# A change to a kernel

A Trainium2 kernel in raw Bass. Each change is traced through the code before it is run; then its result is given, and at the end why.

## The kernel

This version passes the check below. Parts that the changes do not touch are left out, as marked.

~~~python
from contextlib import ExitStack
import numpy as np
import concourse.bass as bass
from concourse import mybir
F32 = mybir.dt.float32
F32R = mybir.dt.float32r
I32 = mybir.dt.int32
BF16 = mybir.dt.bfloat16
ALU = mybir.AluOpType
ACT = mybir.ActivationFunctionType
P = 128
L = 256
E = 512
S = 25088
H = 16
D = E // H
# ... lines 17 to 20 left out
HG = P // D
# ... lines 22 to 26 left out
HS = CH // 2
# ... lines 28 to 30 left out
def f32(ap):
    return ap.bitcast(F32)
class Chain:
    def __init__(self, engine, sem):
        self.engine, self.sem, self.n = engine, sem, 0
# ... lines 36 to 40 left out
        self.engine.wait_ge(self.sem, n)
class Layernorm:
    def __init__(self, nc, dve, x, xn, stats, mv, chain, var_ready, sd_ready, done, xn_ready):
        self.nc, self.dve, self.x, self.xn, self.stats, self.mv = nc, dve, x, xn, stats, mv
        self.chain, self.var_ready, self.sd_ready, self.done, self.xn_ready = chain, var_ready, sd_ready, done, xn_ready
    def moments(self, a):
        nc, mv = self.nc, self.mv
        self.chain.wait(self.chain.add(nc.vector.bn_stats(self.stats[:, a, :], self.x[:, a, :])))
        self.chain.wait(self.chain.add(nc.vector.bn_aggr(mv[:, a, 0:2], self.stats[:, a, :])))
        nc.vector.tensor_scalar_add(mv[:, a, 2:3], mv[:, a, 1:2], EPS).then_inc(self.var_ready, 1)
    def normalised(self, a):
        nc, mv = self.nc, self.mv
        self.dve.wait_ge(self.sd_ready, self.done + a + 1)
        self.chain.wait(self.chain.add(nc.vector.reciprocal(mv[:, a, 3:4], mv[:, a, 2:3])))
        nc.vector.tensor_scalar(self.xn[:, a, :], self.x[:, a, :], mv[:, a, 0:1], mv[:, a, 3:4],
                                ALU.subtract, ALU.mult).then_inc(self.xn_ready, 1)
def roots(nc, act, mv, var_ready, sd_ready, done):
    for a in range(LT):
        act.wait_ge(var_ready, done + a + 1)
        nc.scalar.activation(mv[:, a, 2:3], mv[:, a, 2:3], ACT.Sqrt).then_inc(sd_ready, 1)
def table(nc, keep, function):
    one = keep["one"]
    keep["tables"] += 1
    nc.scalar.activation(one[:, keep["tables"]:keep["tables"] + 1], one[:, 0:1], function)
def keep_clock(nc, keep, to, n):
    zeros = keep["zeros"]
    for _ in range(n):
        nc.tensor.matmul(to, zeros[:, 0:P], zeros[:], start=True, stop=True, skip_group_check=True)
def cross_attention(nc, x, ctxT, wqT, wkT, wvT, woT, wqk, wv, bv, wo, w_all, biases, keep):
    ident, x1, qst, next_weights = keep["ident"], keep["x1"], keep["rows"][0], keep["weights"][1]
    with ExitStack() as stack:
        def sb(name, shape, dt=F32):
            return stack.enter_context(nc.sbuf_tensor(name, shape, dt))
        def sem(name):
            return stack.enter_context(nc.semaphore(name))
        first_w = keep["weights"][0][:, :, :, :].rearrange("p a k n -> p (a k n)").rearrange(
            "p (i k h n) -> p i k h n", i=8, k=2, h=2)
        def gap(name, floats):
            sb(name, [P, floats])
        gap("before_x_combos", 64)
        xc = sb("x_combos", [P, 7, 2, 2, HS], F32R)
        gap("before_more_weights", 16)
        more_w = sb("more_weights", [P, 7, 2, 2, HE], F32R)
        wk, wv_c = [first_w[:, i] for i in range(7)], [more_w[:, i] for i in range(7)]
        raw, tmp = sb("ctx_raw", [P, KE, CH]), sb("x_sum", [P, 2, HS])
        gap("before_k_stack", 48)
        kst, kst_f32 = keep["two_types"](stack, "k_stack", [P, 2, 2, HG, 2, HS])
        parts_r, parts = keep["two_types"](stack, "parts", [P, 4, 2, HS])
        kc, vt = parts[:, 0:3], parts[:, 3]
        kr_hi, kr_lo = sb("k_rows_hi", [P, 2, 2, HS], F32R), sb("k_rows_lo", [P, 2, 2, HS], F32R)
        v_r, v = keep["two_types"](stack, "v", [P, 2, TC, E])
        probs = sb("probs", [P, RING_U, HG * L])
        stats, mv = sb("ln_stats", [P, LT, 6]), sb("ln_mv", [P, LT, 4])
        zeros = keep["zeros"]
        piece, bias, bits = next_weights[:, 3, 2:4, :].bitcast(I32), tmp[:].rearrange("p k n -> p (k n)"), keep["bits"]
        oT, wo_sb = v[:, 0, 0:2, :].rearrange("p a n -> p (a n)").rearrange("p (g l) -> p g l", g=G), raw
        def as_rows(ap):
            return ap.rearrange("p a b -> p (a b)").rearrange("p (k n) -> p k n", k=KE)
        wk_raw, wv_raw = as_rows(probs[:, 0:2, :]), as_rows(probs[:, 2:4, :])
        wq_raw = as_rows(probs[:, 6:8, :])
        x_sb = probs[:, 4, :].rearrange("p (a n) -> p a n", a=LT)
        xn = probs[:, 5, :].rearrange("p (a n) -> p a n", a=LT)
        spare = kst_f32[:, 1, :, :, :, :].rearrange("p i j r n -> p (i j r n)")
        wk_sum = spare[:, 0:2048].rearrange("p (i k n) -> p i k n", i=4, k=2)
        xnT = spare[:, 2048:3072].rearrange("p (k l) -> p k l", k=KE)
        wv_sum = probs[:, 4:6, :].rearrange("p a b -> p (a b)").rearrange("p (i k n) -> p i k n", i=4, k=2)
        qr_hi, qr_lo = (parts_r[:, 2 * b:2 * b + 2, :, :].rearrange("p a r n -> p (a r n)") for b in range(2))
        def as_groups(rows):
            return f32(rows).rearrange("p (g l) -> p g l", g=G)
        w21 = v_r[:, 1, :, :].rearrange("p a n -> p (a n)").rearrange("p (w k b n) -> p w k b n", w=2, k=2, b=2)
        sc = [stack.enter_context(nc.psum_tensor(f"sc{i}", [P, HG * L], F32)) for i in range(2)]
        kp = stack.enter_context(nc.psum_tensor("kp", [P, CH], F32))
        vp = stack.enter_context(nc.psum_tensor("vp", [P, E], F32))
        acc = stack.enter_context(nc.psum_tensor("acc", [P, G, L], F32))
        k2, v2 = (p[:].rearrange("p (r n) -> p r n", r=2) for p in (kp, vp))
        k0 = (k2, sc[0][:, 0:CH].rearrange("p (r n) -> p r n", r=2), k2, k2)
        x_loaded, wq_loaded, wo_loaded = sem("x_loaded"), sem("wq_loaded"), sem("wox_loaded")
        wv_loaded, ctx_loaded = sem("wv_loaded"), sem("ctx_loaded")
        wk_loaded, ctx0_loaded = [sem(f"wk_loaded{i}") for i in range(2)], [sem(f"ctx0_loaded{i}") for i in range(2)]
        ident_zero, const_ready, chain = sem("ident_zero"), sem("const_ready"), sem("dve_chain")
# ... lines 121 to 126 stand in the diff
        wk_summed, wv_summed = sem("wk_summed"), sem("wv_summed")
        wk_hi, wv_hi, wk_ready, wv_ready = sem("wk_hi"), sem("wv_hi"), sem("wk_ready"), sem("wv_ready")
        x_step, x_hi, x_ready = sem("x_step"), sem("x_hi"), sem("x_ready")
        k_made, kt_saved, k11_hi, k11_lo = sem("k_made"), sem("kt_saved"), sem("k11_hi"), sem("k11_lo")
        k_sum, k_hi, k_lo = sem("k_sum"), sem("k_hi"), sem("k_lo")
        hi_moved, lo_moved = [sem(f"hi_moved{q}") for q in range(4)], [sem(f"lo_moved{q}") for q in range(4)]
        hi_twice = [sem(f"hi_twice{q}") for q in range(4)]
        x0_hi, x0_ready = sem("x0_hi"), sem("x0_ready")
        k0_made, v0_made, v0_saved = sem("k0_made"), sem("v0_made"), sem("v0_saved")
        v_made, vt_saved, v11_saved, v_sum = sem("v_made"), sem("vt_saved"), sem("v11_saved"), sem("v_sum")
        scores_ready, probs_ready, probs_used = sem("scores_ready"), sem("probs_ready"), sem("probs_used")
        piece_loaded = [sem(f"piece_loaded{i}") for i in range(2)]
        piece_used = sem("piece_used")
        o_saved, o_projected, x1_ready = sem("o_saved"), sem("o_projected"), sem("x1_ready")
        block = stack.enter_context(nc.Block())
        x_rows = x[0].rearrange("(a p) n -> p a n", p=P)
        SCALE = float(D) ** -0.5
        MOVED = HG * 16
        def quarter(w, i, j):
            return w[:, 2 * j:2 * j + 2, HE * i:HE * (i + 1)]
        FIRST_W, COMBOS = ((0, 0), (0, 1), (1, 0), (1, 1)), (6, 3, 4, 7)
        def w_part(w, w_of, lower_left, s, n):
            if n <= 4:
                i, j = FIRST_W[n - 1]
                return quarter(w, i, j), (w_of[0], w_of[1], w21[:, lower_left], w_of[4])[n - 1]
            return s[:, n - 5], w_of[COMBOS[n - 5] - 1]
        X0 = ((0, 0, 1), (1, 0, 2), (0, 1, 6), (1, 1, 7))
        def x0_part(n):
            k, j, slot = X0[n - 1]
            return quarter(raw, j, k), xc[:, slot - 1]
        def x_source(r, i):
            b11, b12, b21, b22 = (quarter(r, j, k) for k in range(2) for j in range(2))
            return (b11, b21, tmp[:], b12, tmp[:], b11, b22)[i - 1]
        QUADRANT = ((0, 0), (1, 0), (1, 1), (0, 1))
        def v_at(par, q):
            i, j = QUADRANT[q]
            return v[:, par, 2 * j:2 * j + 2, HE * i:HE * (i + 1)]
        BY_HALF = [(t, g) for half, groups in enumerate(((0, 1, 2, 3), (2, 3, 0, 1))) for pair in (groups[:2], groups[2:])
                   for t in (2 * half, 2 * half + 1) for g in pair]
        GROUPS_DONE = (2, 3, 0, 1)
        N = TC * G
        PLACE = (4, 5, 2, 3, 6, 7, 8, 0, 1)
        def unit_of(par, n):
            return n + N * (1 - par)
        def place(par, n):
            return PLACE[unit_of(par, n) % RING_U]
        def weighed_of(par, n):
            u = unit_of(par, n)
            before = u - RING_U if u >= RING_U else max(w for w in range(2 * N) if w % RING_U == u) - 2 * N
            return before + 1 - N * (1 - par)
        SUMS = {3: ("t", 3), 4: ("t", 2), 5: ("t", 1), 6: (2, 2), 7: (3, 3)}
        K_PART = {"t": 0, 1: 0, 2: 2, 3: 1}
        LOOPED = (NC - 5) // 2 * 2
        assert LOOPED == UNITS and UNIT == TC * PIECE
        def chunks(engine, one):
            def flags(c):
                return c == 0, c + 1 < NC, c + 2 < NC, False
            one(0, 0, *flags(0))
            with engine.Fori(0, LOOPED // 2) as i:
                one(i * 2 + 1, 1, False, True, True, True)
                one(i * 2 + 2, 0, False, True, True, True)
            for c in range(LOOPED + 1, NC):
                one(c, c % 2, *flags(c))
        @block.sync
        def _(sp):
            for half in range(2):
                at = slice(2 * half, 2 * half + 2)
                sp.dma_start(wk_raw[:, at, :], wkT[:, at, :]).then_inc(wk_loaded[half], 16)
                sp.dma_start(raw[:, at, :], ctxT[0][:, at, :]).then_inc(ctx0_loaded[half], 16)
            sp.wait_ge(wk_loaded[0], 16)
            sp.dma_start(wv_raw, wvT).then_inc(wv_loaded, 16)
            sp.wait_ge(ctx0_loaded[0], 16)
            sp.dma_start(x_sb, x_rows).then_inc(x_loaded, 16)
            sp.wait_ge(wk_loaded[1], 16)
            sp.dma_start(wq_raw, wqT).then_inc(wq_loaded, 16)
            def stack_rows(m, q, free=False):
                i, half = QUADRANT[q]
                to, at = f32(kst[:, half, i, :, :, :]), q % 2
                if q == 0:
                    sp.wait_ge(k11_hi, m + 1)
                else:
                    sp.wait_ge(k_hi, m * 3 + q)
                for j in range(HG):
                    sp.dma_start(to[0:D, j, :, :], f32(kr_hi[D * j:D * (j + 1), at, :, :])).then_inc(hi_moved[q], 16)
                if q == 0:
                    sp.wait_ge(k11_lo, m + 1)
                else:
                    sp.wait_ge(k_lo, m * 3 + q)
                for j in range(HG):
                    sp.dma_start(to[D:2 * D, j, :, :], f32(kr_lo[D * j:D * (j + 1), at, :, :])).then_inc(lo_moved[q], 16)
                if q == 2 and free:
                    sp.wait_ge(scores_ready, m * (TC * G))
                sp.wait_ge(hi_moved[q], m * MOVED + MOVED)
                sp.dma_start(to[2 * D:3 * D], to[0:D]).then_inc(hi_twice[q], 16)
            def stack_queries():
                to = f32(qst[:, :, :, :])
                sp.wait_ge(q_hi, 1)
                for j in range(HG):
                    sp.dma_start(to[0:D, j, :, :], as_groups(qr_hi)[D * j:D * (j + 1)]).then_inc(q_stacked, 16)
                sp.wait_ge(q_lo, 1)
                for j in range(2):
                    sp.dma_start(to[2 * D:3 * D, j, :, :], as_groups(qr_lo)[D * j:D * (j + 1)]).then_inc(q_stacked, 16)
            stack_rows(0, 0)
            stack_rows(0, 1)
            sp.wait_ge(x0_ready, 4)
            sp.dma_start(raw[:], ctxT[1]).then_inc(ctx_loaded, 16)
            stack_queries()
            sp.wait_ge(wk_ready, 8)
            for q in range(2, 4):
                stack_rows(0, q)
            sp.dma_start(x1[:], x_rows).then_inc(x_loaded, 16)
            wn, bqk, bn = biases
            sp.dma_start(keep["wn"][:], wn).then_inc(keep["bias_loaded"], 16)
            sp.dma_start(keep["bqk"][:], bqk).then_inc(keep["bias_loaded"], 16)
            sp.dma_start(keep["bn"][:], bn).then_inc(keep["bias_loaded"], 16)
            def one(c, par, first, k_next, split_next, looped):
                m = c + 1
                if k_next:
                    for q in range(4):
                        stack_rows(m, q, True)
            chunks(sp, one)
            sp.wait_ge(x_ready, 7 * (NC - 1))
            sp.dma_start(wo_sb[:], woT).then_inc(wo_loaded, 16)
            sp.wait_ge(k_made, (NC - 1) * 7)
            sp.dma_start(next_weights[:, 0, :, :], wv).then_inc(keep["wv_loaded"], 16)
            sp.dma_start(next_weights[:, 1, :, :], wqk[:, :, 0:E]).then_inc(keep["wqk_loaded"], 16)
            sp.dma_start(next_weights[:, 2, :, :], wqk[:, :, E:2 * E]).then_inc(keep["wqk_loaded"], 16)
            sp.dma_start(next_weights[:, 3, :, :], wo).then_inc(keep["wo_loaded"], 16)
            sp.dma_start(bias, bv.partition_broadcast(P)).then_inc(bv_loaded, 16)
        @block.gpsimd
        def _(pool):
            nc.gpsimd.memset(keep["one"][:, 0:1], 1.0).then_inc(one_ready, 1)
            nc.gpsimd.memset(zeros[:], 0.0).then_inc(zeros_ready, 1)
            nc.gpsimd.memset(bits[:], 0).then_inc(piece_used, 1)
            nc.gpsimd.memset(ident[:], 0.0).then_inc(ident_zero, 1)
# ... lines 262 to 267 stand in the diff
            table(nc, keep, ACT.Sqrt)
            def queries_from(a):
                act.wait_ge(xnT_made, a + 1)
                nc.scalar.activation(xnT[:, :, a * P:(a + 1) * P], sc[1][:, a * E:(a + 1) * E].rearrange(
                    "p (k l) -> p k l", k=KE), ACT.Copy).then_inc(xnT_ready, 1)
            def sigmoid(c, par, n, at, first):
                t, g = at
                act.wait_ge(scores_ready, c * (TC * G) + (n + 1))
                if not first:
                    act.wait_ge(probs_used, c * N + weighed_of(par, n))
                elif n >= RING_U:
                    act.wait_ge(probs_used, weighed_of(par, n))
                elif t == 0:
                    act.wait_ge(wv_ready if g >= 2 else wk_ready, 8)
                nc.scalar.activation(probs[:, place(par, n), :], sc[g % 2][:], ACT.Sigmoid).then_inc(probs_ready, 1)
            def k_part(m):
                act.wait_ge(k_made, (m - 1) * 7 + 1)
                nc.scalar.activation(kc[:, 0, :, :], k2, ACT.Copy).then_inc(kt_saved, 1)
            def v_part(m):
                act.wait_ge(v_made, (m - 1) * 7 + 1)
                nc.scalar.activation(vt[:], v2, ACT.Copy).then_inc(vt_saved, 1)
            def k_first(m, first=False):
                act.wait_ge(k_made, (m - 1) * 7 + 2)
                if not first:
                    act.wait_ge(hi_moved[2], m * MOVED)
                nc.scalar.activation(kr_hi[:, 0, :, :], k2, ACT.Copy).then_inc(k11_hi, 1)
            def v_first(m, par):
                act.wait_ge(v_made, (m - 1) * 7 + 2)
                nc.scalar.activation(v_at(par, 0), v2, ACT.Copy).then_inc(v11_saved, 1)
            def wk_round(n):
                if n <= 4:
                    act.wait_ge(wk_loaded[FIRST_W[n - 1][1]], 16)
                else:
                    act.wait_ge(wk_summed, n - 4)
                source, to = w_part(wk_raw, wk, 0, wk_sum, n)
                nc.scalar.activation(to[:, :, 0, :], source, ACT.Copy).then_inc(wk_hi, 1)
            def wv_round(n):
                act.wait_ge(wv_loaded, 16)
                if n > 4:
                    act.wait_ge(wv_summed, n - 4)
                source, to = w_part(wv_raw, wv_c, 1, wv_sum, n)
                nc.scalar.activation(to[:, :, 0, :], source, ACT.Copy).then_inc(wv_hi, 1)
            def x0_round(n):
                act.wait_ge(ctx0_loaded[X0[n - 1][0]], 16)
                source, to = x0_part(n)
                nc.scalar.activation(to[:, :, 0, :], source, ACT.Copy).then_inc(x0_hi, 1)
            def k0_part(q):
                act.wait_ge(k0_made, q + 1)
                if q >= 2:
                    act.wait_ge(hi_moved[q - 2], MOVED)
                nc.scalar.activation(kr_hi[:, q % 2, :, :], k0[q], ACT.Copy).then_inc(k_hi if q else k11_hi, 1)
            def v0_part(q):
                act.wait_ge(v0_made, q + 1)
                nc.scalar.activation(v_at(0, q), v2, ACT.Copy).then_inc(v0_saved, 1)
            wk_round(1)
            x0_round(1)
            wk_round(2)
            x0_round(2)
            wk_round(3)
            wk_round(4)
            wv_round(1)
            wv_round(2)
            wv_round(3)
            k0_part(0)
            wv_round(4)
            roots(nc, act, mv, var_ready, sd_ready, 0)
            x0_round(3)
            x0_round(4)
            k0_part(1)
            v0_part(0)
            for a in range(LT):
                queries_from(a)
            table(nc, keep, ACT.Sigmoid)
            v0_part(1)
            for n in range(5, 9):
                wk_round(n)
            for n in range(5, 9):
                wv_round(n)
            act.wait_ge(q_made, 1)
            nc.scalar.activation(qr_hi, sc[0][:], ACT.Copy, scale=SCALE).then_inc(q_hi, 1)
            to = f32(qst[:, :, :, :])
            act.wait_ge(q_hi, 1)
            for j in range(HG):
                nc.scalar.dma_start(to[D:2 * D, j, :, :], as_groups(qr_hi)[D * j:D * (j + 1)]).then_inc(q_stacked, 16)
            k0_part(2)
            act.wait_ge(q_lo, 1)
            for j in range(2, HG):
                nc.scalar.dma_start(to[2 * D:3 * D, j, :, :], as_groups(qr_lo)[D * j:D * (j + 1)]).then_inc(q_stacked, 16)
# ... lines 356 to 390 left out
        def _(dve):
# ... lines 392 to 422 left out
            def wk_rest(n):
                dve.wait_ge(wk_hi, n)
                source, to = w_part(wk_raw, wk, 0, wk_sum, n)
                nc.vector.tensor_tensor(to[:, :, 1, :], source, f32(to[:, :, 0, :]), ALU.subtract).then_inc(wk_ready, 1)
# ... lines 427 to 570 left out
            for a, projected in enumerate((kp, vp)):
                dve.wait_ge(o_projected, a + 1)
                nc.vector.tensor_tensor(x1[:, a, :], x1[:, a, :], projected[:], ALU.add).then_inc(x1_ready, 1)
                dve.wait_ge(x1_ready, a + 1)
                norm.moments(a)
                norm.normalised(a)
                transposed(a)
            dve.wait_ge(bv_loaded, 16)
            for a, made in enumerate((kp, vp)):
                dve.wait_ge(v1_made, a + 1)
                nc.vector.tensor_tensor(keep["v"][:, a, :], made[:], bias, ALU.add).then_inc(v1_ready, 1)
            dve.wait_ge(v1_ready, LT)
        @block.tensor
        def _(pe):
            pe.wait_ge(zeros_ready, 1)
            keep_clock(nc, keep, kp[:], 11)
            for b in range(G * L // 512):
                nc.tensor.matmul(acc[:, 2 * b:2 * b + 2, :], zeros[:, 0:P], zeros[:], start=True, stop=True,
                                 skip_group_check=True)
            def transposed(a):
                pe.wait_ge(xn_ready, a + 1)
                for k in range(KE):
                    last = nc.tensor.transpose(sc[1][:, a * E + k * P:a * E + (k + 1) * P],
                                               xn[:, a, k * P:(k + 1) * P], ident[:])
                last.then_inc(xnT_made, 1)
            TERMS = ((0, 0), (1, 0), (0, 1))
            FRESH = (1, 3, 6)
            def k_product(m, i, first=False, rows=(0, 1)):
                if rows[0] == 1:
                    pass
                elif i == 1 and first:
                    pe.wait_ge(k_lo, 3)
                elif i == 1:
                    pe.wait_ge(k_sum, (m - 1) * 5)
                elif i == 2:
                    pe.wait_ge(kt_saved, m)
                elif i == 3:
                    pe.wait_ge(k11_lo, m + 1)
                elif i > 3:
                    pe.wait_ge(k_sum, (m - 1) * 5 + (i - 3))
                for r in rows:
                    n = 0
                    for a, b in TERMS:
                        for k in range(2):
                            last = nc.tensor.matmul(k2[:, r, :], wk[i - 1][:, k, a, r * P:(r + 1) * P],
                                                    xc[:, i - 1, k, b, :], start=i in FRESH and r == 0 and n == 0,
                                                    stop=r == 1 and n == 5, skip_group_check=True)
                            n += 1
                if rows[-1] == 1:
                    last.then_inc(k_made, 1)
            def v_product(m, i, first=False, rows=(0, 1)):
                if rows[0] == 1:
                    pass
                elif i == 1 and first:
                    pe.wait_ge(v0_saved, 4)
                elif i == 1:
                    pe.wait_ge(v_sum, (m - 1) * 5)
                elif i == 2:
                    pe.wait_ge(vt_saved, m)
                elif i == 3:
                    pe.wait_ge(v11_saved, m)
                elif i > 3:
                    pe.wait_ge(v_sum, (m - 1) * 5 + (i - 3))
                for r in rows:
                    n = 0
                    for a, b in TERMS:
                        for k in range(2):
                            last = nc.tensor.matmul(v2[:, r, :], xc[:, i - 1, k, b, r * P:(r + 1) * P],
                                                    wv_c[i - 1][:, k, a, :], start=i in FRESH and r == 0 and n == 0,
                                                    stop=r == 1 and n == 5, skip_group_check=True)
                            n += 1
                if rows[-1] == 1:
                    last.then_inc(v_made, 1)
            def scores(c, n, order, free):
                t, g = order[n]
                if free:
                    pe.wait_ge(probs_ready, c * (TC * G) + (n - 1))
                if t % 2 == 0 and g % 2 == 0:
                    q = {(0, 0): 0, (0, 2): 1, (2, 2): 2, (2, 0): 3}[t, g]
                    pe.wait_ge(lo_moved[q], c * MOVED + MOVED)
# ... lines 651 to 658 stand in the diff
                    t, g = order[n]
                    if n not in (units[0], N // 2):
                        pass
                    elif first:
                        pe.wait_ge(v0_saved, 2 if t < 2 else 4)
                    elif t < 2:
                        pe.wait_ge(v11_saved, c)
                        pe.wait_ge(v_sum, (c - 1) * 5 + 3)
                    else:
                        pe.wait_ge(v_sum, (c - 1) * 5 + 5)
                    pe.wait_ge(probs_ready, c * N + (n + 1))
                    for j in range(HG):
                        h = g * HG + j
                        last = nc.tensor.matmul(acc[D * j:D * (j + 1), g, :], v[:, par, t, h * D:(h + 1) * D],
                                                probs[:, place(par, n), j * L:(j + 1) * L], start=False, stop=False,
                                                skip_group_check=True)
                    last.then_inc(probs_used, 1)
            W0 = (wk[0], wk[1], w21[:, 0], wk[4]), (wv_c[0], wv_c[1], w21[:, 1], wv_c[4])
            X0_OF = {0: (xc[:, X0[0][2] - 1], xc[:, X0[1][2] - 1]), 1: (xc[:, X0[2][2] - 1], xc[:, X0[3][2] - 1])}
            def k_block(q):
                i, half = QUADRANT[q]
                pe.wait_ge(x0_ready, 1 if q == 0 else 2 * half + 2)
                pe.wait_ge(wk_ready, 1 if q == 0 else 2 * i + 2)
                if q == 2:
                    pe.wait_ge(k11_lo, 1)
                elif q == 3:
                    pe.wait_ge(k_lo, 2)
                n = 0
                for h in range(2):
                    if q == 0 and h == 1:
                        keep_clock(nc, keep, sc[0][:, 0:CH], 4)
                        pe.wait_ge(wk_ready, 2)
                        pe.wait_ge(x0_ready, 2)
                    w, x = W0[0][2 * i + h], X0_OF[half][h]
                    for r in range(2):
                        for a, b in TERMS:
                            for k in range(2):
                                last = nc.tensor.matmul(k0[q][:, r, :], w[:, k, a, r * P:(r + 1) * P], x[:, k, b, :],
                                                        start=n == 0, stop=n == 23, skip_group_check=True)
                                n += 1
                last.then_inc(k0_made, 1)
            def v_block(q):
                i, half = QUADRANT[q]
                pe.wait_ge(wv_ready, 2 * i + 2)
                if q:
                    pe.wait_ge(v0_saved, q)
                n = 0
                for h in range(2):
                    w, x = W0[1][2 * i + h], X0_OF[half][h]
                    for r in range(2):
                        for a, b in TERMS:
                            for k in range(2):
                                last = nc.tensor.matmul(v2[:, r, :], x[:, k, b, r * P:(r + 1) * P], w[:, k, a, :],
                                                        start=n == 0, stop=n == 23, skip_group_check=True)
                                n += 1
                last.then_inc(v0_made, 1)
            k_block(0)
            k_block(1)
            v_block(0)
            pe.wait_ge(const_ready, 1)
            for a in range(LT):
                transposed(a)
            v_block(1)
            pe.wait_ge(wq_loaded, 16)
            pe.wait_ge(xnT_ready, LT)
            pe.wait_ge(k_lo, 1)
            for g in range(G):
                for k in range(KE):
                    last = nc.tensor.matmul(sc[0][:, g * L:(g + 1) * L], wq_raw[:, k, g * P:(g + 1) * P],
                                            xnT[:, k, :], start=k == 0, stop=k == KE - 1)
            last.then_inc(q_made, 1)
            for q in range(2, 4):
                k_block(q)
                v_block(q)
# ... lines 733 to 738 stand in the diff
                def unit(n):
                    scores(c, n, order, not (first and n < 2))
                def pair(p):
                    unit(2 * p)
                    unit(2 * p + 1)
                def keys(i, rows=(0, 1)):
                    if rows[0] == 0:
                        pe.wait_ge(x_ready, c * 7 + i)
                    k_product(m, i, first, rows)
                def values(i, rows=(0, 1)):
                    v_product(m, i, first, rows)
                def keys_around(i, scored, n):
                    keys(i, (0,))
                    scored(n)
                    keys(i, (1,))
                def last_pair(p):
                    scores(m, 2 * p, order, True)
                    scores(m, 2 * p + 1, order, True)
                def ahead_of_last():
                    pair(0)
                    keys(1)
                    pair(1)
                    keys(2)
                    values(1)
                    pair(2)
                    keys(3)
                    pair(3)
                    keys(4)
                    weigh(c, par, range(8), order)
                    for p in range(4, 7):
                        pair(p)
                        keys(p + 1)
                    pair(7)
                    values(2)
                    last_pair(0)
                    weigh(c, par, range(8, N), order)
                    for p in range(1, 5):
                        values(p + 2)
                        last_pair(p)
                    values(7)
                def last():
                    weigh(c, par, range(2), order)
                    pair(5)
                    weigh(c, par, range(2, 6), order)
                    pair(6)
                    weigh(c, par, range(6, 10), order)
                    pair(7)
                    weigh(c, par, range(10, N), order)
                def alone():
                    pair(0)
                    keys(1)
                    values(1)
                    pair(1)
                    keys(2)
                    values(2)
                    pair(2)
                    keys(3)
                    values(3)
                    pair(3)
                    keys(4)
                    values(4)
                    weigh(c, par, range(8), order, first)
                    pair(4)
                    keys(5)
                    values(5)
                    pair(5)
                    keys(6)
                    values(6)
                    pair(6)
                    keys(7)
                    pair(7)
                    values(7)
                    weigh(c, par, range(8, N), order, first)
                def odd():
                    keys_around(1, pair, 0)
                    values(1)
                    pair(1)
                    keys(2)
                    values(2)
                    pair(2)
# ... lines 819 to 897 left out
def self_attention(nc, scales, s3, bo, w_all, keep):
# ... lines 899 to 902 left out
    with ExitStack() as stack:
        def sb(name, shape, dt=F32):
            return stack.enter_context(nc.sbuf_tensor(name, shape, dt))
        def sem(name):
            return stack.enter_context(nc.semaphore(name))
# ... lines 908 to 928 left out
        mask_one, heads_one, heads_step, const_ready = (
# ... lines 930 to 949 left out
        def _(pool):
# ... lines 951 to 954 left out
            nc.gpsimd.affine_select(out=heads[:], in_=heads[:], compare_op=ALU.is_ge, fill=0.0, base=0,
                                    pattern=[[P, G], [1, P]], channel_multiplier=-D).then_inc(heads_step, 1)
            pool.wait_ge(heads_step, 1)
            nc.gpsimd.affine_select(out=heads[:], in_=heads[:], compare_op=ALU.is_ge, fill=0.0, base=D - 1,
                                    pattern=[[-P, G], [-1, P]], channel_multiplier=D).then_inc(const_ready, 1)
            pool.wait_ge(mask_one, 1)
            for at in (0, L):
                nc.gpsimd.affine_select(out=mask[:, at:at + P], in_=mask[:, at:at + P], compare_op=ALU.is_ge,
                                        fill=0.0, base=0, pattern=[[1, P]],
                                        channel_multiplier=-1).then_inc(const_ready, 1)
# ... lines 965 to 984 left out
        def _(dve):
# ... lines 986 to 1010 left out
            dve.wait_ge(const_ready, 3)
# ... lines 1012 to 1047 left out
        def _(pe):
# ... lines 1049 to 1058 left out
            def scores(g):
# ... lines 1060 to 1065 left out
                for j in range(HG):
                    rows = slice(D * j, D * (j + 1))
# ... lines 1068 to 1071 left out
            def weigh(g):
# ... lines 1073 to 1075 left out
                for s in range(LT):
                    for j in range(HG):
                        h = g * HG + j
                        last = nc.tensor.matmul(cx_p[D * j:D * (j + 1), g, s * P:L], v[:, s, h * D:(h + 1) * D],
# ... lines 1080 to 1088 left out
            pe.wait_ge(const_ready, 1)
# ... lines 1090 to 1151 left out
def mlp(nc, w_all, out, keep):
    x2, raw, raw_loaded = keep["x2"], keep["raw"], keep["raw_loaded"]
    w_hi, w_lo, w_rounded, w_split = keep["w_hi"], keep["w_lo"], keep["w_rounded"], keep["w_split"]
    with ExitStack() as stack:
        def sb(name, shape, dt=F32):
            return stack.enter_context(nc.sbuf_tensor(name, shape, dt))
        def sem(name):
            return stack.enter_context(nc.semaphore(name))
# ... lines 1160 to 1167 left out
        py = [stack.enter_context(nc.psum_tensor(f"py{i}", [P, E], F32)) for i in range(LT)]
# ... lines 1169 to 1321 left out
def build(nc, x, ctxT, wqT, wkT, wvT, woT, wqk, bqk, wv, bv, wn, bn, wo, bo,
          w_all, s1, s2, sh1, sh2, s3, out):
    with ExitStack() as stack:
        def sb(name, shape, dt=F32):
            return stack.enter_context(nc.sbuf_tensor(name, shape, dt))
        def sem(name):
            return stack.enter_context(nc.semaphore(name))
# ... lines 1329 to 1391 left out
~~~

## The check

Each version is built for the chip and then run in the instruction-level simulator with its race detector on. The run must end, and the outputs must be finite and agree with the reference within bounds. A version can fail by a data race, a semaphore race, a deadlock, NaN or inf, wrong values, a read of memory that it has not written, or a refusal by the build. The simulator fills memory that was never written with NaN and refuses most reads of bytes that still belong to an earlier tile. The race detector takes semaphore waits and drains, with what follows from them, as order. Queue order serves between TensorE's matmuls and transposes, except in the row-tile case below; on another engine it does not order a compute instruction's write after an earlier compute instruction's read, whatever the distance. It also counts as data races, when nothing orders them, two engines on one PSUM bank and 32-partition quadrant, reads included; two matmuls from different row tiles of one tiling mode into one bank and quadrant; and two Pool instructions in which different Q7 cores both read or both write the same 16 partitions, the cores being counted from each operand's start partition. A wait on an engine's compute instruction covers its earlier compute instructions. Most reads of SBUF or PSUM bytes last written under another tensor's name are refused, padding included.

## Change 1, to the kernel above

~~~diff
--- before.py
+++ after.py
@@ -121,6 +121,7 @@
         var_ready, sd_ready, xn_ready = sem("var_ready"), sem("sd_ready"), sem("xn_ready")
         xnT_made, xnT_ready, q_made = sem("xnT_made"), sem("xnT_ready"), sem("q_made")
         one_ready, zeros_ready = sem("one_ready"), sem("zeros_ready")
+        q_rows_zero, k_rows_zero = sem("q_rows_zero"), [sem(f"k_rows_zero{i}") for i in range(2)]
         xn1_ready, xn1T_made, xn1T_ready = sem("xn1_ready"), sem("xn1T_made"), sem("xn1T_ready")
         bv_loaded, v1_made, v1_ready = sem("bv_loaded"), sem("v1_made"), sem("v1_ready")
         q_hi, q_lo, q_stacked = sem("q_hi"), sem("q_lo"), sem("q_stacked")
@@ -262,6 +263,11 @@
             pool.wait_ge(ident_zero, 1)
             nc.gpsimd.affine_select(out=ident[:], in_=ident[:], compare_op=ALU.not_equal, fill=1.0,
                                     base=0, pattern=[[-1, P]], channel_multiplier=1).then_inc(const_ready, 1)
+            nc.gpsimd.memset(f32(qst[3 * D:P, :, :, :]), 0.0).then_inc(q_rows_zero, 1)
+            nc.gpsimd.memset(kst_f32[3 * D:P, 0, :, :, :, :], 0.0).then_inc(k_rows_zero[0], 1)
+            pool.wait_ge(wk_ready, 8)
+            pool.wait_ge(q_made, 1)
+            nc.gpsimd.memset(kst_f32[3 * D:P, 1, :, :, :, :], 0.0).then_inc(k_rows_zero[1], 1)
         @block.scalar
         def _(act):
             act.wait_ge(one_ready, 1)
@@ -651,8 +657,8 @@
                     pe.wait_ge(hi_twice[q], c * 16 + 16)
                 for j in range(HG):
                     last = nc.tensor.matmul(sc[g % 2][:, j * L:(j + 1) * L],
-                                            kst[0:3 * D, t // 2, g // 2, j, g % 2, t % 2 * P:(t % 2 + 1) * P],
-                                            qst[0:3 * D, j, g, :], start=True, stop=True)
+                                            kst[:, t // 2, g // 2, j, g % 2, t % 2 * P:(t % 2 + 1) * P],
+                                            qst[:, j, g, :], start=True, stop=True)
                 last.then_inc(scores_ready, 1)
             def weigh(c, par, units, order, first=False):
                 for n in units:
@@ -733,6 +739,9 @@
             for ready in (wk_ready, wv_ready):
                 pe.wait_ge(ready, 8)
             pe.wait_ge(q_stacked, 3 * MOVED)
+            pe.wait_ge(q_rows_zero, 1)
+            for zero in k_rows_zero:
+                pe.wait_ge(zero, 1)
             def one(c, par, first, k_next, split_next, looped):
                 m = c + 1
                 order = BY_HALF
~~~

### Trace

1. The hunks, in order.
- Hunk 1 adds semaphores `q_rows_zero` and `k_rows_zero[0..1]`.
- Hunk 2 adds three Pool memsets on partitions 96..127 (`3 * D:P`, D = 32): `f32(qst[...])`, `kst_f32[..., 0, ...]` and `kst_f32[..., 1, ...]`. The last stands behind waits on `wk_ready` 8 and `q_made` 1.
- Hunk 3 widens the operands of the score matmul from `0:3 * D` to all 128 partitions of `kst` and `qst`; output `sc[g % 2]` as before.
- Hunk 4 makes PE wait for the three new semaphores before `one` is defined and the chunk loop runs.

2. Semaphores. Each new one is incremented once by 1 and waited for once with value 1, outside the loop. No wait can be met by two different increments. The Pool waits use 8, the full count of `wk_rest` increments (n = 1..8), and 1, the only `q_made` increment.

3. Deadlock? `q_made` is raised by the query matmuls, which PE issues before `k_block(2)` and before the hunk 4 waits. PE itself already waits `wk_ready` 8 just above the new lines. Pool's block ends with the new lines, since `@block.scalar` follows. `const_ready` is raised before them, so `pe.wait_ge(const_ready, 1)` is not held back. The chain is wk_ready/q_made, third memset, PE wait, with no edge returning.

4. Third memset against `spare`. `spare = kst_f32[:, 1, ...]` covers all 128 partitions, 2·4·2·HS floats each. With CH = 512 (`kp` one bank, `raw` KE x CH reused as `wo_sb`), HS = 256 and `spare` has 4096 floats. `wk_sum` is 0:2048 and `xnT` is 2048:3072, both including partitions 96..127. Is every access to them finished before the memset?
- `xnT` is written by ACT in `queries_from` (`xnT_ready`), read by the query matmuls behind `pe.wait_ge(xnT_ready, LT)`. `last.then_inc(q_made, 1)` sits on the last of them, and a wait on it covers the earlier ones. `pool.wait_ge(q_made, 1)` orders both.
- `wk_sum` is the source for n = 5..8 in `w_part`. ACT reads it in `wk_round(n)`, raising `wk_hi` to n. DVE `wk_rest(n)` waits `wk_hi` n, reads it, raises `wk_ready`. At `wk_ready` = 8, `wk_rest(8)` is complete, and through `wk_hi` 8 so are all ACT reads. The writes precede `wk_summed`, which ACT waits for at n − 4 = 1..4, so they are covered as well.
- The existing line `sp.wait_ge(wk_ready, 8)` before `stack_rows(0, 2)` guards the same region for the same reason. `pool.wait_ge(wk_ready, 8)` closes this one.

5. Second memset, `kst_f32[96:128, 0]`, has no wait. Who else touches half 0? `stack_rows` with q = 0, 1 (QUADRANT (0,0), (1,0), half 0) writes `to[0:D]`, `to[D:2 * D]` and `to[2 * D:3 * D]`: partitions 0..95 only. No view in the printed lines aliases half 0; `spare` is half 1. The partitions are disjoint. The same holds for the third memset against `stack_rows(0, 2)` and `(0, 3)`, which may run at the same time on partitions 0..95 of half 1.

6. First memset, `qst[96:128]`, has no wait. `qst` is `keep["rows"][0]`. Its printed writers are `stack_queries` (0:32 and 64:96 for j = 0, 1) and the ACT DMAs (32:64, and 64:96 for j = 2, 3): 4 + 2 + 4 + 2 = 12 DMAs, 192 = `3 * MOVED`. None reaches partition 96. Later reuse of `keep["rows"]` in `self_attention` is left out; it follows the end of this block.

7. Neighbours on Pool. The check counts two Pool instructions as racing when different Q7 cores both read or both write the same 16 partitions, cores counted from each operand's start partition. The Pool queue now holds:
- `memset(one)`, ordered with nothing on Pool by itself; `memset(zeros)`; `memset(bits)`; `memset(ident)`; then `pool.wait_ge(ident_zero, 1)`, which covers all four earlier instructions.
- `affine_select(out=ident[:], ...)`, start partition 0. PE transposes 128 x 128 blocks with `ident[:]`, so it spans 128 partitions. Partitions 96..111 are written by core 6, 112..127 by core 7.
- `memset(f32(qst[3 * D:P, ...]))`, start partition 96, 32 partitions. Counted from the start, partitions 96..111 fall to core 0 and 112..127 to core 1.

8. Does anything order these two? The `affine_select` raises `const_ready`, but Pool never waits on it; the next line is the memset. The Trainium skill, page "GPSIMD Engine Reference", states that consecutive Pool instructions are no barrier between the Q7 cores: each core starts the next instruction when its own share is done. Core 0 can therefore write partitions 96..111 for the `qst` memset while core 6 still writes the same partitions for `ident`. The rule as given is stated on the 16 partitions, not on shared bytes, and it names both-read and both-write cases, so different tensors do not exempt the pair. The pair is unordered on every schedule. The second memset has the same relation to the `affine_select`.

9. The memsets among themselves. All three start at partition 96 with 32 partitions, so the same cores 0 and 1 serve the same partitions: no conflict. The third is behind `q_made`, which follows PE's `const_ready` wait, so it alone is ordered after the `affine_select`. The earlier Pool instructions all start at partition 0 as printed, which is why the version before the change has no such pair.

10. The widened matmul. K goes from 96 to 128, the array's limit; the output is 256 fp32 columns, inside one bank. Both added row blocks are zero after hunk 4's waits, so the extra terms are 0·0 and the scores are unchanged. In trips c = 0 and a middle c, `stack_rows` rewrites only partitions 0..95, and in the last it is not called, so the zeros persist. Half 1 held finite `wk_sum` and `xnT` data, replaced by the third memset.

11. Names and types. `kst` is read by PE while the memsets write through `kst_f32`. `two_types` is defined in lines left out, so whether these are two tensor names is not visible. The `qst` memset goes through a bitcast of the same tensor. Whether a float32 memset is accepted as producer of a float32r operand, the Trainium skill does not say. Neither point is decided by the printed lines.

12. Weighing. Steps 2 to 6 and 10 close. Step 11 leaves two unseen risks, a build refusal or a refused read under another name; the read would come only at the first scores. Step 8 is shown by printed lines, holds on every schedule, and is met within the first Pool instructions. The forecast is a data race between the `ident` `affine_select` and the `qst` memset on partitions 96..127.

Verdict before the run: it fails with a data race (chance of passing: 27 in 100).

### Result

The version failed with a data race.

~~~text
RaceCondition: Serialization hazard (Pool instruction with Q7 core 6 writing SBUF partitions 96-111 then Pool instruction with Q7 core 0 writing SBUF partitions 96-111): the earlier instruction is Pool instruction #10 and engine Pool is only synchronized with Pool instructions through #8 when the current instruction issues; two Q7 cores both reading, or both writing, the same 16 SBUF partitions at the same time can corrupt data and hang the Pool engine (seen on trn2 hardware). Make the Pool engine wait for the earlier instruction's completion before it issues the current one.
Earlier instruction:
I-477 :  PL TensorScalarAffineSelect out=[dt.float32@ident_set:[[128, 128], [1, 128]]] in=[R[Pool_val_1065353216_478], dt.float32@ident_set:[[128, 128], [1, 128]]] base=0 pattern=[[-1, 128]] channel_multiplier=1 compare_op=AluOpType.not_equal fill_value=nan  update:S[const_ready]++1
Current instruction:
I-480 :  PL Memset out=[dt.float32@rows_r_set+393216:[[4096, 32], [1, 4096]]] mode=Const constant=0  update:S[q_rows_zero]++1
~~~

## Why change 1 failed

Another version passed the same check. Against the failing version:

~~~diff
--- before.py
+++ after.py
@@ -263,11 +263,14 @@
             pool.wait_ge(ident_zero, 1)
             nc.gpsimd.affine_select(out=ident[:], in_=ident[:], compare_op=ALU.not_equal, fill=1.0,
                                     base=0, pattern=[[-1, P]], channel_multiplier=1).then_inc(const_ready, 1)
+            pool.wait_ge(const_ready, 1)
             nc.gpsimd.memset(f32(qst[3 * D:P, :, :, :]), 0.0).then_inc(q_rows_zero, 1)
-            nc.gpsimd.memset(kst_f32[3 * D:P, 0, :, :, :, :], 0.0).then_inc(k_rows_zero[0], 1)
+            pool.wait_ge(q_rows_zero, 1)
+            nc.gpsimd.memset(f32(kst[3 * D:P, 0, :, :, :, :]), 0.0).then_inc(k_rows_zero[0], 1)
             pool.wait_ge(wk_ready, 8)
             pool.wait_ge(q_made, 1)
-            nc.gpsimd.memset(kst_f32[3 * D:P, 1, :, :, :, :], 0.0).then_inc(k_rows_zero[1], 1)
+            pool.wait_ge(k_rows_zero[0], 1)
+            nc.gpsimd.memset(f32(kst[3 * D:P, 1, :, :, :, :]), 0.0).then_inc(k_rows_zero[1], 1)
         @block.scalar
         def _(act):
             act.wait_ge(one_ready, 1)
~~~

The new `nc.gpsimd.memset(f32(qst[3 * D:P, :, :, :]), 0.0)` (I-480) directly follows the `affine_select` on `ident[:]` (I-477), and Pool has no wait between them. The last Pool wait, `pool.wait_ge(ident_zero, 1)`, precedes I-477. The deciding rule comes from the check and the message: two unordered Pool instructions race when different Q7 cores write the same 16 partitions, cores counted from each operand's start partition. I-477 starts at partition 0, so partitions 96-111 fall to core 96/16 = 6. I-480 starts at 3·32 = 96, so they fall to core 0. The tensors differ; the rule concerns partitions, not bytes. In the passing kernel I-477 was the last instruction of this Pool block.

The repair adds `pool.wait_ge(const_ready, 1)` before the memset, so it issues after I-477 completes: a real ordering, not a silenced check. It also chains the memsets and writes through `f32(kst[...])`; whether those edits are needed is not run.

The message says such a pair can corrupt data and hang Pool on trn2. The Trainium skill, page "GPSIMD Engine Reference", confirms that consecutive Pool instructions are no barrier between cores. The message reports the harm as seen on trn2 hardware; the simulator run does not itself show it on a chip.

The trace in hindsight. Steps 7 and 8 decided it: cores 6 and 0 on partitions 96..111, no Pool wait on `const_ready`, the pair the message names. Step 4 inferred CH = 512, whose definition is left out, and from it HS = 256; step 6 rested on left-out reuse of `keep["rows"]`. Step 11: the run reached the simulator, so no build refusal, and the passing version keeps a float32 memset of `qst`. The name doubt on `kst_f32` stays not run, since the passing version writes through `f32(kst[...])`. Step 9's claim that the memsets need no mutual order is also not run; the passing version adds those waits.

To carry over. When a change adds a Pool instruction whose operand starts at a different partition than an earlier unwaited Pool instruction, map both to Q7 cores from their start partitions and check for a Pool wait or an explicit drain that covers the earlier one wherever different cores both read or both write the same 16 partitions, even for different tensors.
